# A change to a kernel

A Trainium2 kernel in raw Bass. Each change is traced through the code before it is run; then its result is given, and at the end why.

## The inputs

From the reference program:

~~~python
kernel_name = 'mk_rec_standalone_d1_rec_r8_9e02f9'
_drawn_inputs = setup_inputs
def setup_inputs(seed: int=0):
    np.random.seed(seed)
    _w = jnp.asarray
    def _rec_inputs():
        import jax
        import jax.numpy as jnp
        _rk = jax.random.key(seed)
        r_input_data = jax.random.uniform(jax.random.fold_in(_rk, 1), (512, 12500), jnp.float32, 0.0, 1)
        return r_input_data
    r_input_data = _rec_inputs()
    def _L0_rec_setup():
        import jax, jax.numpy as jnp
        import numpy as np
        B, N_DIMS, EMBED_DIM = (1024, 12500, 16)
        H1, H2 = (128, 64)
        def _xavier(key, shape):
            fan_in, fan_out = (shape[-1], shape[-2] if len(shape) > 1 else shape[-1])
            lim = jnp.sqrt(6.0 / (fan_in + fan_out)).astype(jnp.float32)
            return jax.random.uniform(key, shape, jnp.float32, -lim, lim)
        key = jax.random.key(seed)
        ks = jax.random.split(key, 9)
        input_data = jax.random.uniform(ks[0], (B, N_DIMS), jnp.float32)
        W_lin = _xavier(ks[1], (1, N_DIMS))
        b_lin = jnp.zeros((1,), jnp.float32)
        factors = _xavier(ks[2], (N_DIMS, EMBED_DIM))
        W1 = _xavier(ks[3], (H1, EMBED_DIM))
        b1 = jnp.zeros((H1,), jnp.float32)
        W2 = _xavier(ks[4], (H2, H1))
        b2 = jnp.zeros((H2,), jnp.float32)
        W3 = _xavier(ks[5], (1, H2))
        b3 = jnp.zeros((1,), jnp.float32)
        return {'input_data': input_data, 'W_lin': W_lin, 'b_lin': b_lin, 'factors': factors, 'W1': W1, 'b1': b1, 'W2': W2, 'b2': b2, 'W3': W3, 'b3': b3}
    _L0_rec_all = _L0_rec_setup()
    _L0_rec_in = {k: v for k, v in _L0_rec_all.items() if k in ('W_lin', 'b_lin', 'factors', 'W1', 'b1', 'W2', 'b2', 'W3', 'b3')}
    del _L0_rec_all
    return {'r_input_data': r_input_data, 'L0_rec_W_lin': _L0_rec_in['W_lin'], 'L0_rec_b_lin': _L0_rec_in['b_lin'], 'L0_rec_factors': _L0_rec_in['factors'], 'L0_rec_W1': _L0_rec_in['W1'], 'L0_rec_b1': _L0_rec_in['b1'], 'L0_rec_W2': _L0_rec_in['W2'], 'L0_rec_b2': _L0_rec_in['b2'], 'L0_rec_W3': _L0_rec_in['W3'], 'L0_rec_b3': _L0_rec_in['b3']}
def setup_inputs(seed=0):
    import zlib
    import numpy as np
    out = dict(_drawn_inputs(seed))
    spreads = {'L0_rec_b1': (0.0, 0.8), 'L0_rec_b2': (0.0, 2.0)}
    factors = {'L0_rec_W2': 4.205,
     'r_input_data': 3.761,
     'L0_rec_W_lin': 8.0,
     'L0_rec_factors': 4.932,
     'L0_rec_W1': 7.117}
    for name, (base, spread) in spreads.items():
        noise = np.random.default_rng([zlib.crc32(name.encode()), seed]).standard_normal(out[name].shape)
        drawn = base * np.exp(spread * noise) if base else spread * noise
        out[name] = jnp.asarray(drawn.astype(out[name].dtype))
    for name, factor in factors.items():
        out[name] = (out[name] * factor).astype(out[name].dtype)
    return out
~~~

## The kernel

This version passes the check below.

~~~python
from contextlib import ExitStack
import concourse.bass as bass
from concourse import mybir
F32 = mybir.dt.float32
BF16 = mybir.dt.bfloat16
ALU = mybir.AluOpType
ACT = mybir.ActivationFunctionType
AX_X = mybir.AxisListType.X
P = 128
B = 512
D = 12500
E = 16
H1, H2 = 128, 64
QUAD = 32
TILES = P // QUAD
BLOCK = B // TILES
HALF = B // 2
CHUNKS = -(-D // P)
W = E + 1
ROWS = W + 1
GROUP = TILES
GW = GROUP * W
XW = GROUP * B
ROW = GW + XW
RING = 4
LAPS = 6
GROUPS = LAPS * RING
HEAD = 2
assert GROUPS * GROUP + HEAD == CHUNKS
SHARE = XW * 9 // 16
EARLY = RING - 1
C_W1 = 0
C_W2 = C_W1 + H1
C_W3 = C_W2 + H2
C_B2 = C_W3 + 2
C_SUMS = C_B2 + 1
C_A = C_SUMS + 2
C_B = C_A + 1
C_PAIR = C_B + 1
C_ALL = C_PAIR + TILES
FIRST = C_ALL + GW + HEAD * B
ONE_LIN, ONE = 30, 31
def build(nc, first, groups, last, out):
    with ExitStack() as ctx:
        def sb(name, shape, dt=F32):
            return ctx.enter_context(nc.sbuf_tensor(name, shape, dt))
        def psum(name, shape):
            return ctx.enter_context(nc.psum_tensor(name, shape, F32))
        def sem(name):
            return ctx.enter_context(nc.semaphore(name))
        xw = sb("xw", [P, C_ALL + RING * ROW])
        xl = sb("xl", [P, ROW])
        sql = sb("sql", [P, XW])
        fsql = sb("fsql", [P, GROUP, E])
        gl = sb("gl", [P, GROUP])
        sq = sb("sq", [P, RING, XW])
        fsq = sb("fsq", [P, RING, GROUP * E])
        gz = sb("gz", [P, RING, GROUP * ROWS])
        par = xw[:, 0:C_ALL]
        pick = sb("pick", [QUAD, P], BF16)
        ones = sb("ones", [QUAD, B], BF16)
        zeros = sb("zeros", [QUAD, B], BF16)
        warm = sb("warm", [P, 1])
        emb_sb = sb("emb_sb", [P, B])
        h1_sb = sb("h1_sb", [P, B])
        h2_sb = sb("h2_sb", [P, HALF])
        line = sb("line", [P, BLOCK])
        s2 = sb("s2", [P, BLOCK])
        sig = sb("sig", [P, BLOCK])
        y = sb("y", [P, BLOCK])
        emb = psum("emb", [P, B])
        h2 = psum("h2", [P, B])
        h1 = [psum(f"h1_{q}", [P, B]) for q in range(TILES)]
        sums = psum("sums", [P, B])
        fin = psum("fin", [P, B])
        loaded = [sem(f"loaded{r}") for r in range(RING)]
        half_loaded = [sem(f"half_loaded{h}") for h in range(2)]
        cleared = sem("cleared")
        inits_set = sem("inits_set")
        act_squared = sem("act_squared")
        dve_squared = sem("dve_squared")
        embedded = sem("embedded")
        squares_used = sem("squares_used")
        fsq_done = sem("fsq_done")
        g_done = sem("g_done")
        rest_zeroed = sem("rest_zeroed")
        last_fsq = sem("last_fsq")
        last_g = sem("last_g")
        last_squared = sem("last_squared")
        emb_copied = [sem(f"emb_copied{q}") for q in range(TILES)]
        h1_done = sem("h1_done")
        h1_relu = [sem(f"h1_relu{q}") for q in range(TILES)]
        h2_done = sem("h2_done")
        h2_relu = sem("h2_relu")
        sums_done = sem("sums_done")
        line_done = sem("line_done")
        s2_done = sem("s2_done")
        fin_done = sem("fin_done")
        sig_done = sem("sig_done")
        y_done = sem("y_done")
        stored = sem("stored")
        def slot_row(r, a, b):
            return xw[:, C_ALL + r * ROW + a:C_ALL + r * ROW + b]
        def factors(row):
            return row.rearrange("p (c k) -> p c k", k=W)[:, :, 0:E]
        def samples(r, a, b):
            return slot_row(r, GW + a, GW + b)
        def last_samples(h, c):
            return xl[:, GW + (h * GROUP + c) * HALF:GW + (h * GROUP + c + 1) * HALF]
        def quarter(q):
            return slice(q * BLOCK, (q + 1) * BLOCK)
        def squares_weights(r, c):
            return gz[:, r, c * ROWS:(c + 1) * ROWS]
        h2_bank = (h2, emb)
        def pair(k):
            return slice(k * BLOCK, (k + 1) * BLOCK)
        b2 = par[:, C_B2:C_B2 + 1]
        block = ctx.enter_context(nc.Block())
        @block.sync
        def _(sp):
            sp.dma_start(xw[:, 0:FIRST], first).then_inc(loaded[0], 16)
            for n in range(1, GROUPS):
                if n >= RING:
                    sp.wait_ge(embedded, n - RING + 1)
                    sp.wait_ge(act_squared, n - RING + 2)
                    sp.wait_ge(dve_squared, n - RING + 2)
                sp.dma_start(slot_row(n % RING, 0, ROW), groups[n - 1]).then_inc(loaded[n % RING], 16)
            middle = GW + XW // 2
            sp.dma_start(xl[:, 0:middle], last[:, 0:middle]).then_inc(half_loaded[0], 16)
            sp.dma_start(xl[:, middle:ROW], last[:, middle:ROW]).then_inc(half_loaded[1], 16)
            sp.wait_ge(y_done, 1)
            sp.dma_start(out.rearrange("(q b) -> q b", b=BLOCK), y[::QUAD, :]).then_inc(stored, 16)
            sp.wait_ge(stored, 16)
        @block.gpsimd
        def _(pool):
            nc.gpsimd.memset(pick[:, :], 0.0).then_inc(cleared, 1)
            nc.gpsimd.memset(ones[:, :], 0.0).then_inc(cleared, 1)
            nc.gpsimd.memset(zeros[:, :], 0.0).then_inc(inits_set, 1)
            pool.wait_ge(cleared, 2)
            nc.gpsimd.memset(pick[0:1, ONE_LIN:ONE + 1], 1.0).then_inc(inits_set, 1)
            nc.gpsimd.memset(ones[0:1, :], 1.0).then_inc(inits_set, 1)
            nc.gpsimd.memset(samples(0, HEAD * B, XW), 0.0).then_inc(rest_zeroed, 1)
            nc.gpsimd.memset(sq[:, RING - 1, 0:SHARE], 0.0).then_inc(act_squared, 1)
            nc.gpsimd.memset(sq[:, RING - 1, SHARE:XW], 0.0).then_inc(dve_squared, 1)
            nc.gpsimd.memset(gz[:, 0:EARLY, :], 0.0).then_inc(squares_used, EARLY)
            nc.gpsimd.memset(gz[:, EARLY, :], 0.0).then_inc(g_done, 1)
        @block.scalar
        def _(act):
            nc.scalar.activation(warm[:, :], nc.const_aps.tensor(0.0, (P, 1), F32), ACT.Sigmoid)
            act.wait_ge(rest_zeroed, 1)
            with act.Fori(0, LAPS) as lap:
                for r in range(RING):
                    act.wait_ge(loaded[r], (lap + 1) * 16)
                    act.wait_ge(squares_used, lap * RING + r + 1)
                    nc.scalar.activation(sq[:, r, 0:SHARE], samples(r, 0, SHARE), ACT.Square).then_inc(act_squared, 1)
            for h in range(2):
                act.wait_ge(half_loaded[h], 16)
                half = slice(h * XW // 2, h * XW // 2 + XW // 4)
                nc.scalar.activation(sql[:, half], xl[:, GW + half.start:GW + half.stop], ACT.Square).then_inc(last_squared, 1)
                act.wait_ge(embedded, GROUPS + h + 1)
                for q in (2 * h, 2 * h + 1):
                    nc.scalar.copy(emb_sb[:, quarter(q)], emb[:, quarter(q)]).then_inc(emb_copied[q], 1)
            for q in (2, 3):
                act.wait_ge(h1_done, q + 1)
                nc.scalar.activation(h1_sb[:, quarter(q)], h1[q][:, 0:BLOCK], ACT.Relu).then_inc(h1_relu[q], 1)
            act.wait_ge(h2_done, 4)
            nc.scalar.activation(h2_sb[:, pair(1)], h2_bank[1][:, 0:BLOCK], ACT.Relu, bias=b2).then_inc(h2_relu, 1)
            act.wait_ge(fin_done, 1)
            nc.scalar.activation(sig[:, :], fin[:, 0:BLOCK], ACT.Sigmoid).then_inc(sig_done, 1)
        @block.vector
        def _(dve):
            def factor_squares(dst, f):
                return nc.vector.scalar_tensor_tensor(out=dst, in0=f, scalar=-0.5, in1=f, op0=ALU.mult, op1=ALU.mult)
            dve.wait_ge(rest_zeroed, 1)
            dve.wait_ge(g_done, 1)
            with dve.Fori(0, LAPS) as lap:
                for r in range(RING):
                    dve.wait_ge(loaded[r], (lap + 1) * 16)
                    dve.wait_ge(squares_used, lap * RING + r + 1)
                    slot = fsq[:, r, :].rearrange("p (c k) -> p c k", k=E)
                    factor_squares(slot, factors(slot_row(r, 0, GW))).then_inc(fsq_done, 1)
                    dve.wait_ge(fsq_done, lap * RING + r + 1)
                    sums_at = gz[:, r, :].rearrange("p (c k) -> p c k", k=ROWS)[:, :, W]
                    nc.vector.tensor_reduce(sums_at, slot, AX_X, ALU.add).then_inc(g_done, 1)
                    x = samples(r, SHARE, XW)
                    nc.vector.tensor_tensor(sq[:, r, SHARE:XW], x, x, ALU.mult).then_inc(dve_squared, 1)
            def last_square(h):
                half = slice(h * XW // 2 + XW // 4, (h + 1) * XW // 2)
                x = xl[:, GW + half.start:GW + half.stop]
                nc.vector.tensor_tensor(sql[:, half], x, x, ALU.mult).then_inc(last_squared, 1)
            dve.wait_ge(half_loaded[0], 16)
            factor_squares(fsql[:, :, :], factors(xl[:, 0:GW])).then_inc(last_fsq, 1)
            last_square(0)
            dve.wait_ge(last_fsq, 1)
            nc.vector.tensor_reduce(gl[:, :], fsql[:, :, :], AX_X, ALU.add).then_inc(last_g, 1)
            for q in (0, 1):
                dve.wait_ge(h1_done, q + 1)
                nc.vector.tensor_scalar(h1_sb[:, quarter(q)], h1[q][:, 0:BLOCK], 0.0, None, ALU.max).then_inc(h1_relu[q], 1)
            dve.wait_ge(half_loaded[1], 16)
            last_square(1)
            dve.wait_ge(h2_done, 2)
            nc.vector.tensor_scalar(h2_sb[:, pair(0)], h2_bank[0][:, 0:BLOCK], b2, 0.0, ALU.add, ALU.max).then_inc(h2_relu, 1)
            dve.wait_ge(sums_done, 1)
            nc.vector.tensor_scalar(line[:, :], sums[:, 0:BLOCK], par[:, C_A:C_A + 1], par[:, C_B:C_B + 1],
                                    ALU.mult, ALU.add).then_inc(line_done, 1)
            dve.wait_ge(line_done, 1)
            nc.vector.tensor_tensor(s2[:, :], sums[:, 0:BLOCK], line[:, :], ALU.mult).then_inc(s2_done, 1)
            dve.wait_ge(sig_done, 1)
            nc.vector.tensor_scalar(y[:, :], sig[:, :], 5.0, 0.5, ALU.mult, ALU.add).then_inc(y_done, 1)
        @block.tensor
        def _(pe):
            def add(acc, weights, data):
                return nc.tensor.matmul(acc, weights, data, start=False, stop=True, skip_group_check=True)
            pe.wait_ge(inits_set, 3)
            nc.tensor.matmul(emb[:, :], pick[:, :], ones[:, :], start=True, stop=True)
            for acc in (sums, fin):
                nc.tensor.matmul(acc[:, 0:BLOCK], zeros[:, 0:P], zeros[:, 0:BLOCK], start=True, stop=True)
            def emb_products(r):
                for c in range(GROUP):
                    last = add(emb[QUAD * c:QUAD * c + W, :], slot_row(r, c * W, (c + 1) * W),
                               samples(r, c * B, (c + 1) * B))
                return last
            def square_products(r):
                for c in range(GROUP):
                    last = add(emb[QUAD * c:QUAD * c + ROWS, :], squares_weights(r, c), sq[:, r, c * B:(c + 1) * B])
                return last
            pe.wait_ge(rest_zeroed, 1)
            pe.wait_ge(squares_used, EARLY)
            with pe.Fori(0, LAPS) as lap:
                for r in range(RING):
                    pe.wait_ge(act_squared, lap * RING + r + 1)
                    pe.wait_ge(dve_squared, lap * RING + r + 1)
                    pe.wait_ge(g_done, lap * RING + r + 1)
                    square_products((r - 1) % RING).then_inc(squares_used, 1)
                    pe.wait_ge(loaded[r], (lap + 1) * 16)
                    emb_products(r).then_inc(embedded, 1)
            def column(c):
                return par[:, c:c + 1]
            def row_product(acc, weights, data, width=1):
                for q in range(TILES):
                    last = add(acc[QUAD * q:QUAD * q + width, 0:BLOCK], weights(q), data(q))
                return last
            def quarters(t):
                return lambda q: t[:, quarter(q)]
            def group_squares(c):
                row_product(fin, lambda q: squares_weights(RING - 1, c)[:, W:ROWS],
                            lambda q: sq[:, RING - 1, c * B + q * BLOCK:c * B + (q + 1) * BLOCK])
            def dense(acc, first, weights, units, data):
                for u in range(0, units, QUAD):
                    last = nc.tensor.matmul(acc[first + u:first + u + QUAD, 0:BLOCK],
                                            par[:, weights + u:weights + u + QUAD], data, start=True, stop=True)
                return last
            def last_embedding(h):
                for c in range(GROUP):
                    last = add(emb[QUAD * c:QUAD * c + W, h * HALF:(h + 1) * HALF], xl[:, c * W:(c + 1) * W],
                               last_samples(h, c))
                last.then_inc(embedded, 1)
            def first_layer(q):
                pe.wait_ge(emb_copied[q], 1)
                dense(h1[q], 0, C_W1, H1, emb_sb[:, quarter(q)]).then_inc(h1_done, 1)
            def second_layer(q):
                pe.wait_ge(h1_relu[q], 1)
                dense(h2_bank[q // 2], q % 2 * H2, C_W2, H2, h1_sb[:, quarter(q)]).then_inc(h2_done, 1)
            pe.wait_ge(half_loaded[0], 16)
            last_embedding(0)
            pe.wait_ge(g_done, GROUPS + 1)
            pe.wait_ge(act_squared, GROUPS + 1)
            group_squares(0)
            first_layer(0)
            group_squares(1)
            first_layer(1)
            pe.wait_ge(half_loaded[1], 16)
            last_embedding(1)
            second_layer(0)
            second_layer(1)
            pe.wait_ge(dve_squared, GROUPS + 1)
            group_squares(2)
            first_layer(2)
            first_layer(3)
            row_product(sums, lambda q: par[:, C_SUMS:C_SUMS + 2], quarters(emb_sb), 2).then_inc(sums_done, 1)
            group_squares(3)
            second_layer(2)
            second_layer(3)
            pe.wait_ge(last_g, 1)
            pe.wait_ge(last_squared, 4)
            for c in range(GROUP):
                row_product(fin, lambda q: gl[:, c:c + 1],
                            lambda q: sql[:, (q // 2 * GROUP + c) * HALF + q % 2 * BLOCK:(q // 2 * GROUP + c) * HALF + (q % 2 + 1) * BLOCK])
            pe.wait_ge(s2_done, 1)
            row_product(fin, lambda q: par[:, C_PAIR + q:C_PAIR + q + 1], lambda q: s2[:, :])
            pe.wait_ge(h2_relu, 2)
            row_product(fin, lambda q: par[:, C_W3 + q % 2:C_W3 + q % 2 + 1],
                        lambda q: h2_sb[:, pair(q // 2)]).then_inc(fin_done, 1)
def kernel(r_input_data, L0_rec_W_lin, L0_rec_b_lin, L0_rec_factors, L0_rec_W1, L0_rec_b1,
           L0_rec_W2, L0_rec_b2, L0_rec_W3, L0_rec_b3):
    import numpy as np
    import concourse.bacc as bacc
    from concourse.bass_utils import run_bass_kernel_spmd
    xt = np.asarray(r_input_data).T
    weights = np.concatenate([np.asarray(L0_rec_factors), np.asarray(L0_rec_W_lin).T], axis=1)
    full = GROUPS * GROUP * P
    xs = xt[:full].reshape(GROUPS, GROUP, P, B).transpose(0, 2, 1, 3)
    ws = weights[:full].reshape(GROUPS, GROUP, P, W).transpose(0, 2, 1, 3).reshape(GROUPS, P, GW)
    groups = np.concatenate([ws[:-1], xs[:-1].reshape(GROUPS - 1, P, XW)], axis=2)
    halves = xs[-1].reshape(P, GROUP, 2, HALF).transpose(0, 2, 1, 3).reshape(P, XW)
    last = np.concatenate([ws[-1], halves], axis=1)
    first = np.zeros((P, FIRST), np.float32)
    for q in range(0, P, QUAD):
        first[q:q + E, C_W1:C_W1 + H1] = np.asarray(L0_rec_W1).T
        first[q:q + E, C_SUMS] = 1
        first[q + E:q + ROWS, C_SUMS + 1] = 1
        first[q, C_A] = 0.5
        first[q + 1, C_B] = 1
        first[q:q + 2, C_PAIR + q // QUAD] = 1
    first[ONE, C_W1:C_W1 + H1] = np.asarray(L0_rec_b1)
    first[:, C_W2:C_W2 + H2] = np.asarray(L0_rec_W2).T
    for h in range(2):
        first[h * H2:(h + 1) * H2, C_W3 + h] = np.asarray(L0_rec_W3)[0]
        first[h * H2:(h + 1) * H2, C_B2] = np.asarray(L0_rec_b2)
    first[ONE_LIN, C_SUMS + 1] = np.asarray(L0_rec_b_lin)[0]
    first[ONE, C_SUMS + 1] = np.asarray(L0_rec_b3)[0]
    for c in range(HEAD):
        x, w = xt[full + c * P:full + (c + 1) * P], weights[full + c * P:full + (c + 1) * P]
        first[:len(x), C_ALL + c * W:C_ALL + (c + 1) * W] = w
        first[:len(x), C_ALL + GW + c * B:C_ALL + GW + (c + 1) * B] = x
    nc = bacc.Bacc("TRN2", target_bir_lowering=False, num_devices=1)
    arrays = {"first": first, "groups": groups, "last": last}
    args = [nc.dram_tensor(name, a.shape, F32, kind="ExternalInput").ap() for name, a in arrays.items()]
    args.append(nc.dram_tensor("out", (B,), F32, kind="ExternalOutput").ap())
    build(nc, *args)
    return run_bass_kernel_spmd(nc, [arrays], core_ids=[0]).results[0]["out"]
~~~

## The check

Each version is built for the chip and then run in the instruction-level simulator with its race detector on. The run must end, and the outputs must be finite and agree with the reference within bounds. A version can fail by a data race, a semaphore race, a deadlock, NaN or inf, wrong values, a read of memory that it has not written, or a refusal by the build. The simulator fills memory that was never written with NaN and refuses most reads of bytes that still belong to an earlier tile. The race detector takes semaphore waits and drains, with what follows from them, as order. Queue order serves between TensorE's matmuls and transposes, except in the row-tile case below; on another engine it does not order a compute instruction's write after an earlier compute instruction's read, whatever the distance. It also counts as data races, when nothing orders them, two engines on one PSUM bank and 32-partition quadrant, reads included; two matmuls from different row tiles of one tiling mode into one bank and quadrant; and two Pool instructions in which different Q7 cores both read or both write the same 16 partitions, the cores being counted from each operand's start partition. A wait on an engine's compute instruction covers its earlier compute instructions. Most reads of SBUF or PSUM bytes last written under another tensor's name are refused, padding included.

## Change 1, to the kernel above

~~~diff
--- before.py
+++ after.py
@@ -26,8 +26,9 @@
 LAPS = 6
 GROUPS = LAPS * RING
 HEAD = 2
-assert GROUPS * GROUP + HEAD == CHUNKS
-SHARE = XW * 9 // 16
+ENDS = 4
+assert (GROUPS - 1) * GROUP + HEAD + ENDS == CHUNKS
+SHARE = XW * 5 // 8
 EARLY = RING - 1
 C_W1 = 0
 C_W2 = C_W1 + H1
@@ -37,10 +38,12 @@
 C_A = C_SUMS + 2
 C_B = C_A + 1
 C_PAIR = C_B + 1
-C_ALL = C_PAIR + TILES
+C_ONE = C_PAIR + TILES
+C_END = C_ONE + 1
+C_ALL = C_END + ENDS * W
 FIRST = C_ALL + GW + HEAD * B
 ONE_LIN, ONE = 30, 31
-def build(nc, first, groups, last, out):
+def build(nc, first, groups, ends, out):
     with ExitStack() as ctx:
         def sb(name, shape, dt=F32):
             return ctx.enter_context(nc.sbuf_tensor(name, shape, dt))
@@ -49,16 +52,17 @@
         def sem(name):
             return ctx.enter_context(nc.semaphore(name))
         xw = sb("xw", [P, C_ALL + RING * ROW])
-        xl = sb("xl", [P, ROW])
-        sql = sb("sql", [P, XW])
-        fsql = sb("fsql", [P, GROUP, E])
-        gl = sb("gl", [P, GROUP])
+        xe = sb("xe", [P, ENDS, B])
+        sqe = sb("sqe", [P, ENDS, B])
+        part = sb("part", [P, 2, B])
+        fsqe = sb("fsqe", [P, ENDS, E])
+        ge = sb("ge", [P, ENDS])
         sq = sb("sq", [P, RING, XW])
         fsq = sb("fsq", [P, RING, GROUP * E])
         gz = sb("gz", [P, RING, GROUP * ROWS])
         par = xw[:, 0:C_ALL]
-        pick = sb("pick", [QUAD, P], BF16)
-        ones = sb("ones", [QUAD, B], BF16)
+        pick = sb("pick", [1, P], BF16)
+        ones = sb("ones", [1, B], BF16)
         zeros = sb("zeros", [QUAD, B], BF16)
         warm = sb("warm", [P, 1])
         emb_sb = sb("emb_sb", [P, B])
@@ -74,8 +78,8 @@
         sums = psum("sums", [P, B])
         fin = psum("fin", [P, B])
         loaded = [sem(f"loaded{r}") for r in range(RING)]
-        half_loaded = [sem(f"half_loaded{h}") for h in range(2)]
-        cleared = sem("cleared")
+        end_loaded = [sem(f"end_loaded{t}") for t in range(ENDS)]
+        pick_cleared = sem("pick_cleared")
         inits_set = sem("inits_set")
         act_squared = sem("act_squared")
         dve_squared = sem("dve_squared")
@@ -84,8 +88,11 @@
         fsq_done = sem("fsq_done")
         g_done = sem("g_done")
         rest_zeroed = sem("rest_zeroed")
-        last_fsq = sem("last_fsq")
-        last_g = sem("last_g")
+        end_fsq = sem("end_fsq")
+        end_g = sem("end_g")
+        end_squared = sem("end_squared")
+        part_done = sem("part_done")
+        ends_added = sem("ends_added")
         last_squared = sem("last_squared")
         emb_copied = [sem(f"emb_copied{q}") for q in range(TILES)]
         h1_done = sem("h1_done")
@@ -105,8 +112,6 @@
             return row.rearrange("p (c k) -> p c k", k=W)[:, :, 0:E]
         def samples(r, a, b):
             return slot_row(r, GW + a, GW + b)
-        def last_samples(h, c):
-            return xl[:, GW + (h * GROUP + c) * HALF:GW + (h * GROUP + c + 1) * HALF]
         def quarter(q):
             return slice(q * BLOCK, (q + 1) * BLOCK)
         def squares_weights(r, c):
@@ -125,54 +130,58 @@
                     sp.wait_ge(act_squared, n - RING + 2)
                     sp.wait_ge(dve_squared, n - RING + 2)
                 sp.dma_start(slot_row(n % RING, 0, ROW), groups[n - 1]).then_inc(loaded[n % RING], 16)
-            middle = GW + XW // 2
-            sp.dma_start(xl[:, 0:middle], last[:, 0:middle]).then_inc(half_loaded[0], 16)
-            sp.dma_start(xl[:, middle:ROW], last[:, middle:ROW]).then_inc(half_loaded[1], 16)
+            for t in range(ENDS):
+                sp.dma_start(xe[:, t, :], ends[t]).then_inc(end_loaded[t], 16)
             sp.wait_ge(y_done, 1)
             sp.dma_start(out.rearrange("(q b) -> q b", b=BLOCK), y[::QUAD, :]).then_inc(stored, 16)
             sp.wait_ge(stored, 16)
         @block.gpsimd
         def _(pool):
-            nc.gpsimd.memset(pick[:, :], 0.0).then_inc(cleared, 1)
-            nc.gpsimd.memset(ones[:, :], 0.0).then_inc(cleared, 1)
-            nc.gpsimd.memset(zeros[:, :], 0.0).then_inc(inits_set, 1)
-            pool.wait_ge(cleared, 2)
-            nc.gpsimd.memset(pick[0:1, ONE_LIN:ONE + 1], 1.0).then_inc(inits_set, 1)
-            nc.gpsimd.memset(ones[0:1, :], 1.0).then_inc(inits_set, 1)
             nc.gpsimd.memset(samples(0, HEAD * B, XW), 0.0).then_inc(rest_zeroed, 1)
-            nc.gpsimd.memset(sq[:, RING - 1, 0:SHARE], 0.0).then_inc(act_squared, 1)
+            nc.gpsimd.memset(gz[:, EARLY, :], 0.0).then_inc(g_done, 1)
+            nc.gpsimd.memset(gz[:, 0:EARLY, :], 0.0).then_inc(squares_used, EARLY)
             nc.gpsimd.memset(sq[:, RING - 1, SHARE:XW], 0.0).then_inc(dve_squared, 1)
-            nc.gpsimd.memset(gz[:, 0:EARLY, :], 0.0).then_inc(squares_used, EARLY)
-            nc.gpsimd.memset(gz[:, EARLY, :], 0.0).then_inc(g_done, 1)
         @block.scalar
         def _(act):
             nc.scalar.activation(warm[:, :], nc.const_aps.tensor(0.0, (P, 1), F32), ACT.Sigmoid)
             act.wait_ge(rest_zeroed, 1)
+            act.wait_ge(act_squared, 1)
             with act.Fori(0, LAPS) as lap:
                 for r in range(RING):
                     act.wait_ge(loaded[r], (lap + 1) * 16)
                     act.wait_ge(squares_used, lap * RING + r + 1)
                     nc.scalar.activation(sq[:, r, 0:SHARE], samples(r, 0, SHARE), ACT.Square).then_inc(act_squared, 1)
-            for h in range(2):
-                act.wait_ge(half_loaded[h], 16)
-                half = slice(h * XW // 2, h * XW // 2 + XW // 4)
-                nc.scalar.activation(sql[:, half], xl[:, GW + half.start:GW + half.stop], ACT.Square).then_inc(last_squared, 1)
-                act.wait_ge(embedded, GROUPS + h + 1)
-                for q in (2 * h, 2 * h + 1):
-                    nc.scalar.copy(emb_sb[:, quarter(q)], emb[:, quarter(q)]).then_inc(emb_copied[q], 1)
+            for t in (1, 2):
+                act.wait_ge(end_loaded[t], 16)
+                nc.scalar.activation(sqe[:, t, :], xe[:, t, :], ACT.Square).then_inc(end_squared, 1)
+            act.wait_ge(embedded, GROUPS + 1)
+            for q in range(TILES):
+                nc.scalar.copy(emb_sb[:, quarter(q)], emb[:, quarter(q)]).then_inc(emb_copied[q], 1)
             for q in (2, 3):
                 act.wait_ge(h1_done, q + 1)
                 nc.scalar.activation(h1_sb[:, quarter(q)], h1[q][:, 0:BLOCK], ACT.Relu).then_inc(h1_relu[q], 1)
-            act.wait_ge(h2_done, 4)
-            nc.scalar.activation(h2_sb[:, pair(1)], h2_bank[1][:, 0:BLOCK], ACT.Relu, bias=b2).then_inc(h2_relu, 1)
+            for k in (0, 1):
+                act.wait_ge(h2_done, 2 * k + 2)
+                nc.scalar.activation(h2_sb[:, pair(k)], h2_bank[k][:, 0:BLOCK], ACT.Relu, bias=b2).then_inc(h2_relu, 1)
             act.wait_ge(fin_done, 1)
             nc.scalar.activation(sig[:, :], fin[:, 0:BLOCK], ACT.Sigmoid).then_inc(sig_done, 1)
         @block.vector
         def _(dve):
             def factor_squares(dst, f):
                 return nc.vector.scalar_tensor_tensor(out=dst, in0=f, scalar=-0.5, in1=f, op0=ALU.mult, op1=ALU.mult)
+            nc.vector.memset(zeros[:, :], 0.0).then_inc(inits_set, 1)
+            nc.vector.memset(pick[:, :], 0.0).then_inc(pick_cleared, 1)
+            nc.vector.memset(ones[:, :], 1.0).then_inc(inits_set, 1)
+            dve.wait_ge(pick_cleared, 1)
+            nc.vector.memset(pick[:, ONE_LIN:ONE + 1], 1.0).then_inc(inits_set, 1)
+            nc.vector.memset(sq[:, RING - 1, 0:SHARE], 0.0).then_inc(act_squared, 1)
+            dve.wait_ge(loaded[0], 16)
+            factor_squares(fsqe[:, :, :], factors(par[:, C_END:C_ALL])).then_inc(end_fsq, 1)
+            dve.wait_ge(end_fsq, 1)
+            nc.vector.tensor_reduce(ge[:, :], fsqe[:, :, :], AX_X, ALU.add).then_inc(end_g, 1)
             dve.wait_ge(rest_zeroed, 1)
             dve.wait_ge(g_done, 1)
+            dve.wait_ge(dve_squared, 1)
             with dve.Fori(0, LAPS) as lap:
                 for r in range(RING):
                     dve.wait_ge(loaded[r], (lap + 1) * 16)
@@ -184,22 +193,19 @@
                     nc.vector.tensor_reduce(sums_at, slot, AX_X, ALU.add).then_inc(g_done, 1)
                     x = samples(r, SHARE, XW)
                     nc.vector.tensor_tensor(sq[:, r, SHARE:XW], x, x, ALU.mult).then_inc(dve_squared, 1)
-            def last_square(h):
-                half = slice(h * XW // 2 + XW // 4, (h + 1) * XW // 2)
-                x = xl[:, GW + half.start:GW + half.stop]
-                nc.vector.tensor_tensor(sql[:, half], x, x, ALU.mult).then_inc(last_squared, 1)
-            dve.wait_ge(half_loaded[0], 16)
-            factor_squares(fsql[:, :, :], factors(xl[:, 0:GW])).then_inc(last_fsq, 1)
-            last_square(0)
-            dve.wait_ge(last_fsq, 1)
-            nc.vector.tensor_reduce(gl[:, :], fsql[:, :, :], AX_X, ALU.add).then_inc(last_g, 1)
+            def scaled(out, a, t, b, op):
+                return nc.vector.scalar_tensor_tensor(out=out, in0=a, scalar=ge[:, t:t + 1], in1=b, op0=ALU.mult, op1=op)
+            dve.wait_ge(end_loaded[0], 16)
+            dve.wait_ge(end_g, 1)
+            scaled(part[:, 0, :], xe[:, 0, :], 0, xe[:, 0, :], ALU.mult).then_inc(part_done, 1)
+            dve.wait_ge(end_squared, 1)
+            dve.wait_ge(part_done, 1)
+            scaled(part[:, 1, :], sqe[:, 1, :], 1, part[:, 0, :], ALU.add).then_inc(ends_added, 1)
+            dve.wait_ge(end_loaded[3], 16)
+            scaled(sqe[:, 3, :], xe[:, 3, :], 3, xe[:, 3, :], ALU.mult).then_inc(last_squared, 1)
             for q in (0, 1):
                 dve.wait_ge(h1_done, q + 1)
                 nc.vector.tensor_scalar(h1_sb[:, quarter(q)], h1[q][:, 0:BLOCK], 0.0, None, ALU.max).then_inc(h1_relu[q], 1)
-            dve.wait_ge(half_loaded[1], 16)
-            last_square(1)
-            dve.wait_ge(h2_done, 2)
-            nc.vector.tensor_scalar(h2_sb[:, pair(0)], h2_bank[0][:, 0:BLOCK], b2, 0.0, ALU.add, ALU.max).then_inc(h2_relu, 1)
             dve.wait_ge(sums_done, 1)
             nc.vector.tensor_scalar(line[:, :], sums[:, 0:BLOCK], par[:, C_A:C_A + 1], par[:, C_B:C_B + 1],
                                     ALU.mult, ALU.add).then_inc(line_done, 1)
@@ -212,9 +218,9 @@
             def add(acc, weights, data):
                 return nc.tensor.matmul(acc, weights, data, start=False, stop=True, skip_group_check=True)
             pe.wait_ge(inits_set, 3)
-            nc.tensor.matmul(emb[:, :], pick[:, :], ones[:, :], start=True, stop=True)
             for acc in (sums, fin):
                 nc.tensor.matmul(acc[:, 0:BLOCK], zeros[:, 0:P], zeros[:, 0:BLOCK], start=True, stop=True)
+            nc.tensor.matmul(emb[:, :], pick[:, :], ones[:, :], start=True, stop=True)
             def emb_products(r):
                 for c in range(GROUP):
                     last = add(emb[QUAD * c:QUAD * c + W, :], slot_row(r, c * W, (c + 1) * W),
@@ -234,58 +240,53 @@
                     square_products((r - 1) % RING).then_inc(squares_used, 1)
                     pe.wait_ge(loaded[r], (lap + 1) * 16)
                     emb_products(r).then_inc(embedded, 1)
-            def column(c):
-                return par[:, c:c + 1]
+            def by_quarters(acc, width, weights, data):
+                for q in range(TILES):
+                    last = add(acc[QUAD * q:QUAD * q + width, quarter(q)], weights, data[:, quarter(q)])
+                return last
+            def end_products(t):
+                pe.wait_ge(end_loaded[t], 16)
+                return by_quarters(emb, W, par[:, C_END + t * W:C_END + (t + 1) * W], xe[:, t, :])
             def row_product(acc, weights, data, width=1):
                 for q in range(TILES):
                     last = add(acc[QUAD * q:QUAD * q + width, 0:BLOCK], weights(q), data(q))
                 return last
             def quarters(t):
                 return lambda q: t[:, quarter(q)]
-            def group_squares(c):
-                row_product(fin, lambda q: squares_weights(RING - 1, c)[:, W:ROWS],
-                            lambda q: sq[:, RING - 1, c * B + q * BLOCK:c * B + (q + 1) * BLOCK])
             def dense(acc, first, weights, units, data):
                 for u in range(0, units, QUAD):
                     last = nc.tensor.matmul(acc[first + u:first + u + QUAD, 0:BLOCK],
                                             par[:, weights + u:weights + u + QUAD], data, start=True, stop=True)
                 return last
-            def last_embedding(h):
-                for c in range(GROUP):
-                    last = add(emb[QUAD * c:QUAD * c + W, h * HALF:(h + 1) * HALF], xl[:, c * W:(c + 1) * W],
-                               last_samples(h, c))
-                last.then_inc(embedded, 1)
             def first_layer(q):
                 pe.wait_ge(emb_copied[q], 1)
                 dense(h1[q], 0, C_W1, H1, emb_sb[:, quarter(q)]).then_inc(h1_done, 1)
             def second_layer(q):
                 pe.wait_ge(h1_relu[q], 1)
                 dense(h2_bank[q // 2], q % 2 * H2, C_W2, H2, h1_sb[:, quarter(q)]).then_inc(h2_done, 1)
-            pe.wait_ge(half_loaded[0], 16)
-            last_embedding(0)
+            end_products(0)
+            end_products(1)
+            pe.wait_ge(act_squared, GROUPS + 1)
+            pe.wait_ge(dve_squared, GROUPS + 1)
             pe.wait_ge(g_done, GROUPS + 1)
-            pe.wait_ge(act_squared, GROUPS + 1)
-            group_squares(0)
+            square_products(RING - 1)
+            end_products(2)
+            end_products(3).then_inc(embedded, 1)
+            pe.wait_ge(ends_added, 1)
+            row_product(fin, lambda q: par[:, C_ONE:C_ONE + 1], quarters(part[:, 1, :]))
+            pe.wait_ge(end_g, 1)
+            pe.wait_ge(end_squared, 2)
+            row_product(fin, lambda q: ge[:, 2:3], quarters(sqe[:, 2, :]))
             first_layer(0)
-            group_squares(1)
             first_layer(1)
-            pe.wait_ge(half_loaded[1], 16)
-            last_embedding(1)
-            second_layer(0)
-            second_layer(1)
-            pe.wait_ge(dve_squared, GROUPS + 1)
-            group_squares(2)
             first_layer(2)
+            pe.wait_ge(emb_copied[3], 1)
+            row_product(sums, lambda q: par[:, C_SUMS:C_SUMS + 2], quarters(emb_sb), 2).then_inc(sums_done, 1)
             first_layer(3)
-            row_product(sums, lambda q: par[:, C_SUMS:C_SUMS + 2], quarters(emb_sb), 2).then_inc(sums_done, 1)
-            group_squares(3)
-            second_layer(2)
-            second_layer(3)
-            pe.wait_ge(last_g, 1)
-            pe.wait_ge(last_squared, 4)
-            for c in range(GROUP):
-                row_product(fin, lambda q: gl[:, c:c + 1],
-                            lambda q: sql[:, (q // 2 * GROUP + c) * HALF + q % 2 * BLOCK:(q // 2 * GROUP + c) * HALF + (q % 2 + 1) * BLOCK])
+            for q in range(TILES):
+                second_layer(q)
+            pe.wait_ge(last_squared, 1)
+            row_product(fin, lambda q: par[:, C_ONE:C_ONE + 1], quarters(sqe[:, 3, :]))
             pe.wait_ge(s2_done, 1)
             row_product(fin, lambda q: par[:, C_PAIR + q:C_PAIR + q + 1], lambda q: s2[:, :])
             pe.wait_ge(h2_relu, 2)
@@ -298,12 +299,12 @@
     from concourse.bass_utils import run_bass_kernel_spmd
     xt = np.asarray(r_input_data).T
     weights = np.concatenate([np.asarray(L0_rec_factors), np.asarray(L0_rec_W_lin).T], axis=1)
-    full = GROUPS * GROUP * P
-    xs = xt[:full].reshape(GROUPS, GROUP, P, B).transpose(0, 2, 1, 3)
-    ws = weights[:full].reshape(GROUPS, GROUP, P, W).transpose(0, 2, 1, 3).reshape(GROUPS, P, GW)
-    groups = np.concatenate([ws[:-1], xs[:-1].reshape(GROUPS - 1, P, XW)], axis=2)
-    halves = xs[-1].reshape(P, GROUP, 2, HALF).transpose(0, 2, 1, 3).reshape(P, XW)
-    last = np.concatenate([ws[-1], halves], axis=1)
+    looped = (GROUPS - 1) * GROUP * P
+    full = looped + ENDS * P
+    groups = np.concatenate([
+        weights[:looped].reshape(GROUPS - 1, GROUP, P, W).transpose(0, 2, 1, 3).reshape(GROUPS - 1, P, GW),
+        xt[:looped].reshape(GROUPS - 1, GROUP, P, B).transpose(0, 2, 1, 3).reshape(GROUPS - 1, P, XW)], axis=2)
+    ends = np.ascontiguousarray(xt[looped:full]).reshape(ENDS, P, B)
     first = np.zeros((P, FIRST), np.float32)
     for q in range(0, P, QUAD):
         first[q:q + E, C_W1:C_W1 + H1] = np.asarray(L0_rec_W1).T
@@ -319,12 +320,14 @@
         first[h * H2:(h + 1) * H2, C_B2] = np.asarray(L0_rec_b2)
     first[ONE_LIN, C_SUMS + 1] = np.asarray(L0_rec_b_lin)[0]
     first[ONE, C_SUMS + 1] = np.asarray(L0_rec_b3)[0]
+    first[:, C_ONE] = 1
+    first[:, C_END:C_ALL] = weights[looped:full].reshape(ENDS, P, W).transpose(1, 0, 2).reshape(P, ENDS * W)
     for c in range(HEAD):
         x, w = xt[full + c * P:full + (c + 1) * P], weights[full + c * P:full + (c + 1) * P]
         first[:len(x), C_ALL + c * W:C_ALL + (c + 1) * W] = w
         first[:len(x), C_ALL + GW + c * B:C_ALL + GW + (c + 1) * B] = x
     nc = bacc.Bacc("TRN2", target_bir_lowering=False, num_devices=1)
-    arrays = {"first": first, "groups": groups, "last": last}
+    arrays = {"first": first, "groups": groups, "ends": ends}
     args = [nc.dram_tensor(name, a.shape, F32, kind="ExternalInput").ap() for name, a in arrays.items()]
     args.append(nc.dram_tensor("out", (B,), F32, kind="ExternalOutput").ap())
     build(nc, *args)
~~~

### Trace

1. The hunks, in order.
   - Constants: `ENDS = 4`, a new assert, `SHARE = XW * 5 // 8`, columns `C_ONE`, `C_END`, a larger `C_ALL`.
   - Tensors: `xl`, `sql`, `fsql`, `gl` go; `xe`, `sqe`, `part`, `fsqe`, `ge` come; `pick` and `ones` shrink to one partition.
   - Semaphores: `end_loaded[0..3]`, `pick_cleared`, `end_fsq`, `end_g`, `end_squared`, `part_done`, `ends_added` come; `half_loaded`, `cleared`, `last_fsq`, `last_g` go.
   - SP: four end loads. Pool: four memsets left.
   - ACT: wait on `act_squared`, squares of ends 1 and 2, four copies after `embedded`, both h2 relus.
   - DVE: initial memsets, `ge`, end products, one h2 relu removed.
   - PE: init order, `by_quarters`, `end_products`, new tail order.
   - Host: `groups`, `ends`, and new columns in `first`.

2. Constants. CHUNKS = ceil(12500/128) = 98, and 23*4+2+4 = 98. XW = 2048, SHARE = 1280. C_PAIR = 199, C_ONE = 203, C_END = 204, C_ALL = 272, FIRST = 272+68+1024 = 1364. `C_PAIR + q//QUAD` reaches 202, so 203 is free. The first DMA ends exactly where the memset of `samples(0, 1024, 2048)` begins. Net SBUF growth is about 4 KiB on roughly 100 KiB per partition. No overlap and no shortage.

3. Host data. `looped` = 92*128 = 11776, `full` = 12288. `groups` holds 23 rows for n = 1..23. `ends` is chunks 92..95; their weights become `[128, 4*17]` at 204:272. The head takes 128 rows, then 84, with zero padding. Every input row appears once.

4. Init of `pick`, `ones`, `zeros`. DVE clears `pick`, waits `pick_cleared`, and then writes columns 30:32, so the overlapping writes are ordered. `inits_set` gets exactly three increments, and PE waits for 3. Is K = 1 enough? Output row m is pick[0,m]*ones[0,b]: 1 on rows 30 and 31 and 0 elsewhere, over all 128 partitions and 512 columns. The Trainium skill states that a start matmul clears the bank over the quadrants it writes and sets bits for its columns, so every later `add` accumulates. `sums` and `fin` are other banks, which makes the swapped order harmless.

5. Could `act_squared`, now first raised by DVE, race with ACT? ACT waits `act_squared >= 1` before its loop, when only the DVE memset can have raised it; its first increment makes 2. DVE likewise waits `dve_squared >= 1` for Pool's memset and `g_done >= 1` for the other. `squares_used` goes 0 to 3 by Pool, and PE waits for EARLY = 3 before adding. Each value has one possible source.

6. Loop, first trip. PE at r = 0 waits 1, 1, 1 and runs `square_products(3)` on zeroed `sq[:, 3]` and `gz[:, 3]`. The zeros come from DVE (0:1280) and Pool (1280:2048), both covered. `squares_used` becomes 4; ACT and DVE at r = 3 wait for 4 before overwriting slot 3. DVE at r = 0 needs 1, met by Pool's `gz[:, 0:EARLY]` memset. Middle, lap 2, r = 1: PE waits for 10 and uses slot 0, filled by the increment to 10. Last, lap 5, r = 3: PE waits for 24 and uses slot 2.

7. Slot 3 of the last lap. `pe.wait_ge(act_squared, GROUPS + 1)` and its two companions wait for 25, then `square_products(RING - 1)` runs. These squares used to go to `fin`; now they go to `emb` row 17 of each quadrant. `C_SUMS + 1` holds 1 on rows 16 and 17, and C_W1 is zero there, so they count once, as for earlier groups.

8. DVE reading `loaded[0] >= 16` early: could the n = 4 DMA raise it unordered? That DMA waits `dve_squared >= 2`, which follows this wait on DVE. `factors(par[:, C_END:C_ALL])` is 68 columns seen as 4 by 17, cut to 16; `fsqe` is `[P,4,16]` and `ge` `[P,4]`. `end_fsq` orders the reduction after the product. Only `xw` slots are rewritten later, never `par`.

9. End products on DVE. `part[:,0]` = x0*ge0*x0 after `end_loaded[0]` and `end_g`. `end_squared >= 1` is ACT's first square, t = 1; `part_done` covers the other operand; `part[:,1]` = sqe1*ge1 + part0. `sqe[:,3]` = x3*ge3*x3 after `end_loaded[3]`. ACT writes only `sqe` 1 and 2. All operands start at partition 0 in SBUF, so the quadrant hazard in the Trainium skill's VectorE page does not arise. Written before read, each.

10. PE `end_products(t)`: for quarter q it adds `[17, 128]` into `emb[32q:32q+17, quarter(q)]`. Does another quadrant than `c` matter? `W1` and `C_SUMS` columns repeat in all four quadrants and contract all 128 partitions, so each sample column receives each chunk once. Waits on `end_loaded[t]` precede the reads.

11. `fin`. Ends 0 and 1 arrive through `part[:,1]` with `C_ONE`, end 2 through `ge[:,2:3]` with `sqe[:,2]` after `end_squared >= 2`, end 3 through `sqe[:,3]` with `C_ONE` after `last_squared`. Four chunks, each once, at rows 0, 32, 64, 96. The zero matmul had initialised 128 rows by 128 columns.

12. Banks in the tail. ACT copies `emb` after `embedded >= 25`: 24 loop increments plus `end_products(3)`. PE then writes `fin`, `h1[q]` and `sums`, all other banks. `second_layer(2)` reuses `emb` after `h1_relu[2]`, an ACT instruction later than all four copies. DVE reads `h1[0]`, `h1[1]`; PE does not return to them. ACT reads `h2` at `h2_done >= 2` while PE moves to the `emb` bank, and reads that at 4. `sums` is read by DVE after `sums_done`, with no later write. No pair shares a bank unordered.

13. `sums` reads all of `emb_sb` after `emb_copied[3]`; that wait covers ACT's earlier copies. `h2_relu` now counts two ACT increments, and PE waits for 2. The removed DVE relu leaves no consumer behind.

14. Deadlock? PE's wait on `ends_added` needs DVE's end work, which needs ACT's t = 1 square, all before ACT waits on `embedded`. DVE's `h1_done >= 1` follows its `last_squared` increment. ACT's `h1_done >= 4` needs copies already issued; then `h2_done >= 2` needs `h1_relu[0]` and `[1]` from DVE. No cycle.

15. Forecast. The riskiest new access is ACT's squares overwriting slot 3 of `sq`, whose zeros now come from DVE; `act.wait_ge(act_squared, 1)` with the `squares_used` wait closes it. The reuse of the `emb` bank is closed by `pe.wait_ge(h1_relu[q], 1)`. Nothing traced leads to a failure, so a pass is expected.

Verdict before the run: it passes the check (chance of passing: 90 in 100).

### Result

The version passed the check. It also gave the right result on a Trainium2 chip.

## Why change 1 passed

A near version failed with a semaphore race:

~~~text
SemaphoreRace: Activation (I-168) increments semaphore 110:act_squared from 1 to 2 and is not ordered after PE (I-301)'s wait for it >= 1, which can be met by DVE (I-212) (incremented it to 1) and also by this update: on hardware the wait may pass after either.
~~~

From that version to this one:

~~~diff
--- before.py
+++ after.py
@@ -146,4 +146,5 @@
             nc.scalar.activation(warm[:, :], nc.const_aps.tensor(0.0, (P, 1), F32), ACT.Sigmoid)
             act.wait_ge(rest_zeroed, 1)
+            act.wait_ge(act_squared, 1)
             with act.Fori(0, LAPS) as lap:
                 for r in range(RING):
@@ -181,4 +182,5 @@
             dve.wait_ge(rest_zeroed, 1)
             dve.wait_ge(g_done, 1)
+            dve.wait_ge(dve_squared, 1)
             with dve.Fori(0, LAPS) as lap:
                 for r in range(RING):
~~~

The risk lies in the first counts of `act_squared` and `dve_squared`. In the kernel before the change Pool raised both to 1 before its `gz` memsets. The `squares_used` wait on ACT and DVE, met at first only by a later Pool memset, therefore covered both increments, since a wait on an engine's compute instruction covers its earlier compute instructions.

The change breaks that cover twice. DVE's memset of `sq[:, RING - 1, 0:SHARE]` now raises `act_squared`, which no Pool count covers. Pool's `dve_squared` memset now comes after the `gz` memsets, so neither `g_done >= 1` nor `squares_used >= 1` covers it.

The near version lacks `act.wait_ge(act_squared, 1)` and `dve.wait_ge(dve_squared, 1)`. Its message names the first case: PE's wait for `act_squared >= 1` can be met by DVE (I-212) or by Activation (I-168). If ACT came first, PE could read zeros of slot 3 not yet written. The added ACT wait puts DVE's increment before every ACT increment. The DVE wait likewise puts Pool's increment first. The message does not name `dve_squared`, so a race there is likely but not shown.

The deciding rule, from the message and the added waits, is that an increment which a wait did not count, but which can also meet it in place of one that it counted, must be ordered after that wait or after the increments that the wait counted.

The trace in hindsight. The forecast was right. Step 5 decided it: it quotes `act_squared >= 1` before ACT's loop and the matching `dve_squared` wait, and finds one source for each value. It does not say why the waits became necessary, namely that the old Pool order gave cover through `squares_used`. Step 15 presents the ACT wait mainly as guarding the overwrite of slot 3, while the near run shows that it guards the count PE waits for. The pass and the correct chip result settle the doubts about the one-row `pick` and `ones`, the quadrant placement in `by_quarters`, and the reuse of the `emb` bank for that run. The near version on a chip: not run.

To carry over. When initial increments move to another engine, or later on the same queue, list every increment that can meet the first wait on that semaphore. Then check that each of the loop's own increments is still ordered after the initial one or after that wait.
